# A change to a kernel

A Trainium2 kernel in raw Bass. Each change is traced through the code before it is run; then its result is given, and at the end why.

## The inputs

From the reference program:

~~~python
kernel_name = 'mk_gnn_resnorm_d2_gnn_r32_619fd0'
~~~

The reference program's inputs, by name, type and shape:

~~~text
x: float32 [3125, 128]
src: int32 [100000]
dst: int32 [100000]
edge_weight: float32 [100000]
L0_gnn_Wm: float32 [257, 128]
L0_gnn_bm: float32 [128]
L0_gnn_W1: float32 [256, 128]
L0_gnn_b1: float32 [128]
L0_gnn_W2: float32 [128, 128]
L0_gnn_b2: float32 [128]
L1_gnn_W1l: float32 [256, 128]
L1_gnn_b1l: float32 [256]
L1_gnn_W1r: float32 [256, 128]
L1_gnn_W2l: float32 [128, 256]
L1_gnn_b2l: float32 [128]
L1_gnn_W2r: float32 [128, 256]
~~~

## The kernel

This version passes the check below. Parts that the changes do not touch are left out, as marked.

~~~python
import concourse.bass as bass
from concourse import mybir
from contextlib import ExitStack
P = 128
N = 3125
F = 128
HID2 = 256
E = 100000
NT = -(-N // P)
LASTN = N - (NT - 1) * P
SB = 256
NS = -(-E // SB)
LASTE = E - (NS - 1) * SB
NG = -(-NS // 2)
BB = -(-NS // P)
BLAST = NS - (BB - 1) * P
EW = 2 * NG * SB
# ... lines 18 to 35 left out
STARTS = "a superbatch's first destination node, which is below N"
def size(t):
    return LASTN if t == NT - 1 else P
def last_group(t):
    return min(NG - 1, 8 * t + 9)
def turn(t):
    return NG + 5 if t == NT - 1 else last_group(t)
def plan():
# ... lines 44 to 53 left out
    for j in range(5):
        made.append((NG - 3 + j, j, 20, LATE, j == 0))
    return made
PIECES = plan()
DRAIN = ((NG + 4, 5, 0, 8), (NG + 7, 5, 8, 16), (NG + 9, 5, 16, LATE), (NG + 11, 6, 0, LATE))
# ... lines 59 to 62 left out
def gnn_kernel(nc, x, src, dst, w, Wm, bm, W1, b1, W2, b2, W1lT, b1l, W1rT, W2lT, b2l, W2rT, out):
# ... lines 64 to 79 left out
    with ctx:
# ... lines 81 to 107 left out
        ident = sb("ident", [P, P])
        ones_b = sb("ones_b", [P, P], bf16)
        one_r = sb("one_r", [1, P])
        eps = sb("eps", [P, 1])
        scale_c = sb("scale_c", [P, NT])
        large = sb("large", [P, 1], i32)
        cols = sb("cols", [P, 5])
        b2_r = sb("b2_r", [1, F])
        ww9 = sb("ww9", [P, F], bf16)
        w1a, w1b, wc, w2 = (sb(n, [P, F]) for n in ("w1a", "w1b", "wc", "w2"))
        w1r = sb("w1r", [P, HID2])
# ... lines 119 to 122 left out
        bm_c, b1_c, c0_c, b1l_c = cols[:, 0:1], cols[:, 1:2], cols[:, 2:3], cols[:, 3:5]
# ... lines 124 to 136 left out
        (aggT, xr, xTt, hasB, tmp, hT, pt, zr, scB, edge,
         src_n, lo_n, key_n, key3_n, key2_n, gring, hot_l, hot_d, hot_x, S, St, mask, sel, i_key, i_hi, i_rel, quad) = carve(
            area,
            (f32, AW), (f32, F), (f32, P), (f32, P), (f32, P), (f32, P), (bf16, 3, F), (f32, 2, P), (f32, P), (bf16, WR, 512),
            (i32, 2, NS), (f32, 2, NS), (f32, 2, NS), (bf16, 2, 2 * NG), (bf16, NS + 1),
# ... lines 142 to 154 left out
        def x_rows(t):
            return xr_last if t == NT - 1 else xr
        hT_last = gparts[:, NT - 2, :].bitcast(f32)[:, 0:F]
        def hid(t):
            return hT_last if t == NT - 1 else hT
# ... lines 160 to 167 left out
        bank = [ctx.enter_context(nc.psum_tensor(f"bank{i}", [P, 512], f32)) for i in range(8)]
        T_BANK, S_BANK, L_BANK, A_BANK, M0, M1 = bank[0:2], bank[2], bank[3], bank[4:6], bank[6], bank[7]
# ... lines 170 to 188 left out
        l_xr, xr_sb, deg_ps, scale_sb, scale_st = (
            sem(n) for n in ("l_xr", "xr_sb", "deg_ps", "scale_sb", "scale_st"))
        v_ps, hid_sb, o_ps, y_sb, var_sb, sd_sb = (sem(n) for n in ("v_ps", "hid_sb", "o_ps", "y_sb", "var_sb", "sd_sb"))
        x1_sb, x1_T, x1T_sb, zr_ps, zr_sb, parts_sb = (
            sem(n) for n in ("x1_sb", "x1_T", "x1T_sb", "zr_ps", "zr_sb", "parts_sb"))
        x1_st, zr_st = sem("x1_st"), sem("zr_st")
# ... lines 195 to 216 left out
        def dve_at(q):
            return 1 + q * DVE_RUN + NT * sum(DVE_TILE[:q]) + (DVE_COUNT if q else 0)
        def by_shape(eng, usual, general):
            eng.wait_ge(large_ready, 1)
            is_large = eng.value_load(large[0:1, 0:1], min_val=0, max_val=P)
            with eng.If(is_large):
                general()
            with eng.Else():
                usual()
        def tiled(table, t, m):
            return table[t * P:(t + m) * P, :].rearrange("(t p) f -> p t f", p=P)
        def slots(k, off):
# ... lines 229 to 235 stand in the diff
        def pieces(k, off=0):
            return [(c, *p) for c, p in enumerate(PIECES) if p[0] + off == k]
        def width(j):
            return min(512, N - 512 * j)
        @block.sync
        def _(sp):
            for i in range(3):
                sp.dma_start(xin[:, 8 * i:8 * i + 8, :], tiled(x, 8 * i, 8)).then_inc(l_x[i], 16)
            sp.dma_start(xin[0:LASTN, NT - 1, :], x[(NT - 1) * P:N, :]).then_inc(l_x[3], 16)
            sp.dma_start(ws[:, :], Wm[F:2 * F, :]).then_inc(l_ws, 16)
            sp.dma_start(ww_row[0:1, :], Wm[2 * F:2 * F + 1, :]).then_inc(l_ww, 16)
            for tile, table in ((wd[:, :], Wm[0:F, :]), (w1a[:, :], W1[0:F, :]), (w1b[:, :], W1[F:2 * F, :]), (w2[:, :], W2),
                                (w1r[:, :], W1rT), (bm_c, bm.rearrange("(p o) -> p o", o=1)),
                                (b1_c, b1.rearrange("(p o) -> p o", o=1)), (b1l_c[:, 0:1], b1l[0:P].rearrange("(p o) -> p o", o=1)),
                                (b1l_c[:, 1:2], b1l[P:HID2].rearrange("(p o) -> p o", o=1)),
                                (b2_r[:, :], b2.rearrange("(o f) -> o f", o=1))):
# ... lines 252 to 291 left out
            def usual():
# ... lines 293 to 300 left out
                def load_quad(c, h0, h1, stored):
                    sp.wait_ge(piece_ps, c)
                    sp.wait_ge(x1_st, 32 * stored)
                    sp.dma_start(quad[:, 0:h1 - h0, :], tiled(parts_d, h0, h1 - h0)).then_inc(l_quad, 16)
                def load_tile(t):
                    if 0 < t < NT - 1:
                        sp.wait_ge(y_sb, t)
                    sp.dma_start(x_rows(t)[0:size(t), :], x[t * P:t * P + size(t), :]).then_inc(l_xr, 16)
                def store_scale(t):
                    k = size(t)
                    sp.wait_ge(scale_sb, t + 1)
                    sp.dma_start(scale_d[0:1, t * P:t * P + k], scB[0:1, 0:k]).then_inc(scale_st, 16)
                def store_x1(t):
                    k = size(t)
                    sp.wait_ge(x1_sb, t + 1)
                    sp.dma_start(x1_d[t * P:t * P + k, :], hid(t)[0:k, :]).then_inc(x1_st, 16)
                    if t < NT - 2:
                        sp.wait_ge(parts_sb, t + 1)
                        sp.dma_start(parts_d[t * P:t * P + k, :], pt[0:k, :, :].rearrange("p a f -> p (a f)")).then_inc(x1_st, 16)
                def store_zr(t):
                    k = size(t)
                    sp.wait_ge(zr_sb, t + 1)
                    sp.dma_start(zr_d.rearrange("(a p) n -> p a n", p=P)[:, :, t * P:t * P + k], zr[:, :, 0:k]).then_inc(zr_st, 16)
# ... lines 324 to 340 stand in the diff
                sp.wait_ge(ae_ps, NS)
                sp.wait_ge(ae_sb, NS)
                sp.wait_ge(x1_st, 32 * (NT - 2))
                for i, (a, b) in enumerate(((0, 8), (8, 16), (16, 20))):
                    sp.dma_start(gparts[:, a:b, :], tiled(parts_d, a, b - a)).then_inc(l_parts[i], 16)
                sp.dma_start(late[:, 0:NT - 22, :], tiled(parts_d, 20, NT - 22)).then_inc(l_parts[2], 16)
                load_tile(NT - 1)
                store_scale(NT - 2)
                store_x1(NT - 2)
                store_zr(NT - 2)
                store_scale(NT - 1)
                for tile, table in ((w1l[:, :], W1lT), (w2lr[:, :, 0:F], W2lT.rearrange("(a p) f -> p a f", p=P)),
                                    (w2lr[:, :, F:2 * F], W2rT.rearrange("(a p) f -> p a f", p=P)),
                                    (b2b[:, :], b2l.rearrange("(o f) -> o f", o=1).broadcast_to([P, F]))):
                    sp.dma_start(tile, table).then_inc(l_tail, 16)
                sp.wait_ge(scale_st, 16 * NT)
                sp.wait_ge(zr_st, 16 * (NT - 1))
                def load_scale(i):
                    j = ORDER[i]
                    if i:
                        sp.wait_ge(mean_sb, i)
# ... lines 362 to 383 left out
                store_zr(NT - 1)
                sp.wait_ge(x1_st, 32 * (NT - 2) + 32)
                sp.wait_ge(parts_sb, NT)
                sp.wait_ge(zr_st, 16 * NT)
# ... lines 388 to 472 left out
        def _(act):
# ... lines 474 to 490 left out
            nc.scalar.copy(src_f[:, :, :], src_i[:, :, :]).then_inc(src_f_ready, 1)
            act.wait_ge(l_dst, 48)
            nc.scalar.copy(dst_f[:, :, :], dst_i[:, :, :]).then_inc(dst_f_ready, 1)
            def copy_xT(j):
                a, b = 512 * j, min(512 * j + 512, N)
                act.wait_ge(x_T, j + 1)
                nc.scalar.copy(xT[:, a:b], bank[2 + j % 2][:, 0:b - a]).then_inc(x_sb, 1)
# ... lines 498 to 500 left out
            nc.scalar.copy(wp_s[:, 0, :, :], w_s[:, :, :]).then_inc(w_high, 1)
# ... lines 502 to 504 left out
            nc.scalar.copy(wp_s[:, 1, :, :], res[:, :, :]).then_inc(w_mid, 1)
            for j in range(4, NX):
                copy_xT(j)
            for n, (u, tile) in enumerate(((0, lo_n), (1, lo_n), (0, key_n), (1, key_n), (0, key3_n), (1, key3_n))):
                act.wait_ge(nat_T, n + 1)
                nc.scalar.copy(tile[:, u, 0:NS], bank[(6, 7, 0, 1)[n % 4]][:, 0:NS]).then_inc(nat_sb, 1)
            act.wait_ge(nat_T, 7)
            nc.scalar.copy(key2_n[:, 0:NS], bank[0][:, 0:NS]).then_inc(nat_sb, 1)
            act.wait_ge(wd_T, 1)
            nc.scalar.copy(wdT[:, :], bank[5][:, 0:P]).then_inc(wd_sb, 1)
# ... lines 515 to 520 left out
            def usual():
                starts = []
                def adjacent(g):
                    for s in supers(g):
                        if s % RC == 0:
                            starts[:] = nc.values_load_multi_w_load_instructions(
                                d0_r[:, s:min(s + RC, NS)], engines=[mybir.EngineType.Activation], min_val=0, max_val=N - 1,
                                skip_runtime_bounds_check_because=STARTS)[1]
                        at = starts[s % RC]
                        act.wait_ge(ae_ps, s + 1)
                        if s:
                            act.wait_ge(ae_sb, s)
                        nc.scalar.copy(adj[:, :, bass.ds(at, W)], A_BANK[s % 2][:, 0:COLS].rearrange("p (h w) -> p h w", w=W))
                        nc.scalar.copy(aggT[:, bass.ds(at, W)], A_BANK[s % 2][:, 384:384 + W]).then_inc(ae_sb, 1)
                def messages(g):
                    n = edges(g)
                    act.wait_ge(sT_ps, g + 1)
                    if g:
                        act.wait_ge(ae_ps, 2 * g)
# ... lines 540 to 570 stand in the diff
                    act.wait_ge(h1_pre, i + 1)
                    nc.scalar.activation(hB[:, :, 0:width(j)], hB[:, :, 0:width(j)], ACT.Relu).then_inc(h1_sb, 1)
                def of_pair(n, i):
                    t, m = PAIRS[n]
                    return gparts[0:size(t), t:t + m, i * F:(i + 1) * F]
                def split(n):
                    t, m = PAIRS[n]
                    k = size(t)
                    act.wait_ge(gr_ps, n + 1)
                    nc.scalar.copy(of_pair(n, 0), bank[5 + n % 3][0:k, 0:m * HID2].rearrange("p (t f) -> p t f", f=HID2)[:, :, 0:F]).then_inc(g_high, 1)
                    act.wait_ge(g_rest, n + 1)
                    nc.scalar.copy(of_pair(n, 1), gres[0:k, 0:m, :]).then_inc(g_mid, 1)
# ... lines 583 to 587 left out
                for t in range(NT):
                    act.wait_ge(z_var, t + 1)
                    nc.scalar.activation(sd[0:size(t), t % 2:t % 2 + 1], mv[0:size(t), t % 2, 1:2], ACT.Sqrt,
                                         bias=eps[0:size(t), :]).then_inc(z_sd, 1)
            def general():
                def run(q, i):
                    act.wait_ge(q_pe, i * 2 + (pe_at(q) + 2))
                    nc.scalar.copy(q_out[:, :, :], bank[1][:, 0:SB].rearrange("p (u f) -> p u f", f=F)).then_inc(q_act, 1)
# ... lines 596 to 603 left out
                for t in range(NT):
                    k, at = size(t), pe_at(0) + PE_RUN + 5 * t
                    act.wait_ge(q_pe, at + 1)
                    nc.scalar.copy(q_xT[:, 0:k], bank[0][:, 0:k]).then_inc(q_act, 1)
                    act.wait_ge(q_pe, at + 3)
                    nc.scalar.copy(q_aT[:, 0:k], bank[2][:, 0:k]).then_inc(q_act, 1)
                    act.wait_ge(q_pe, at + 4)
                    nc.scalar.activation(q_h[:, 0, 0:k], bank[3][:, 0:k], ACT.Relu, bias=b1_c).then_inc(q_act, 1)
                    act.wait_ge(q_dve, dve_at(1) - NT * 7 + 7 * t + 5)
                    nc.scalar.activation(sd[0:k, 0:1], mv[0:k, 0, 1:2], ACT.Sqrt, bias=eps[0:k, :]).then_inc(q_act, 1)
                runs(1)
                for t in range(NT):
                    k, at = size(t), pe_at(1) + PE_RUN + 3 * t
                    act.wait_ge(q_pe, at + 1)
                    nc.scalar.copy(q_xT[:, 0:k], bank[0][:, 0:k])
                    nc.scalar.copy(q_aT[:, 0:k], bank[2][:, 0:k]).then_inc(q_act, 1)
                    act.wait_ge(q_pe, at + 2)
                    for a in range(2):
                        last = nc.scalar.activation(q_h[:, a, 0:k], bank[3][:, a * P:a * P + k], ACT.Relu, bias=b1l_c[:, a:a + 1])
                    last.then_inc(q_act, 1)
                runs(2)
                for t in range(NT):
                    k = size(t)
                    act.wait_ge(q_dve, dve_at(2) + DVE_RUN + 5 * t + 3)
                    nc.scalar.activation(sd[0:k, 0:1], mv[0:k, 0, 1:2], ACT.Sqrt, bias=eps[0:k, :]).then_inc(q_act, 1)
            by_shape(act, usual, general)
        @block.gpsimd
        def _(pool):
# ... lines 632 to 634 left out
            nc.gpsimd.affine_select(out=ident[:, :], in_=ident[:, :], compare_op=ALU.not_equal, fill=1.0, base=0,
# ... lines 636 to 647 left out
            def usual():
                for g in range(GR, NG):
# ... lines 650 to 682 left out
        def _(dve):
            linked = [0]
            def link(ins):
                linked[0] += 1
                ins.then_inc(order, 1)
                dve.wait_ge(order, linked[0])
# ... lines 689 to 692 left out
            nc.vector.memset(ident[:, :], 0.0).then_inc(clean, 1)
            nc.vector.memset(ones_b[:, :], 1.0)
            nc.vector.memset(one_r[:, :], 1.0)
# ... lines 696 to 699 left out
            link(nc.vector.memset(key3_n[:, :, NS:NS + 1], 0.0))
# ... lines 701 to 704 left out
            link(nc.vector.tensor_copy(num_f[:, :], num_i[:, :]))
            link(nc.vector.tensor_scalar(num_f[:, :], num_f[:, :], 8.0, -float(SLACK), ALU.mult, ALU.add))
            dve.wait_ge(l_ww, 16)
            link(nc.vector.tensor_copy(ww_p[0:1, 0, :], ww_row[0:1, :]))
            link(nc.vector.tensor_tensor(ww_res[0:1, :], ww_row[0:1, :], ww_p[0:1, 0, :], ALU.subtract))
            link(nc.vector.tensor_copy(ww_p[0:1, 1, :], ww_res[0:1, :]))
            nc.vector.tensor_tensor(ww_p[0:1, 2, :], ww_res[0:1, :], ww_p[0:1, 1, :], ALU.subtract).then_inc(ww_ready, 1)
            dve.wait_ge(l_src, 48)
            link(nc.vector.tensor_scalar(hi_i[:, :, :], src_i[:, :, :], 7, None, ALU.logical_shift_right))
            link(nc.vector.tensor_copy(hi_f[:, :, :], hi_i[:, :, :]))
# ... lines 715 to 719 left out
            nc.vector.scalar_tensor_tensor(lo_f[:, :, :], hi_f[:, :, :], -float(P), src_f[:, :, :], ALU.mult, ALU.add).then_inc(rows_ready[0], 1)
# ... lines 721 to 727 left out
            link(nc.vector.tensor_tensor(rel[:, :, :], dst_f[:, :, :], first.broadcast_to([P, BB, SB]), ALU.subtract))
            nc.vector.scalar_tensor_tensor(key_f[:, :, :], hi_f[:, :, :], float(W), rel[:, :, :], ALU.mult, ALU.add).then_inc(rows_ready[1], 1)
# ... lines 730 to 732 left out
            link(nc.vector.tensor_tensor(ends_f[:, :, 0:SB - 1], dst_f[:, :, 0:SB - 1], dst_f[:, :, 1:SB], ALU.not_equal))
            rows_out(1)
            after = dn_f[:, :].unsqueeze(2)
            link(nc.vector.tensor_tensor(ends_f[:, :, SB - 1:SB], dst_f[:, :, SB - 1:SB], after, ALU.not_equal))
            nc.vector.tensor_scalar(mask_s[:, :, :], ends_f[:, :, :], 0.5, -2 * BIG, ALU.subtract, ALU.mult).then_inc(mask_ready, 1)
# ... lines 738 to 740 left out
            link(nc.vector.tensor_tensor(key2_f[:, :, :], dst_f[:, :, P:SB], after.broadcast_to([P, BB, P]), ALU.is_equal))
            nc.vector.scalar_tensor_tensor(key2_f[:, :, :], hi_f[:, :, P:SB], 1.0, key2_f[:, :, :], ALU.add, ALU.mult).then_inc(rows_ready[3], 1)
            rows_out(3)
            nc.vector.scalar_tensor_tensor(key3_f[:, :, :], rel[:, :, :], 1.0, ends_f[:, :, :], ALU.add, ALU.mult).then_inc(rows_ready[2], 1)
# ... lines 745 to 753 left out
            link(nc.vector.tensor_scalar(over[0:1, 2:3], dst_f[0:1, 0, 0:1], 0.0, None, ALU.is_gt))
            link(nc.vector.tensor_scalar(bad[:, 0, :], bad[:, 0, :], float(W - 1), None, ALU.is_gt))
            nc.vector.tensor_reduce(over[:, 0:1], bad[:, :, 0:BB - 1], mybir.AxisListType.XY, ALU.add)
            link(nc.vector.tensor_reduce(over[0:BLAST, 1:2], bad[0:BLAST, :, BB - 1:BB], mybir.AxisListType.XY, ALU.add))
            link(nc.vector.tensor_reduce(over[:, 3:4], over[:, 0:3], mybir.AxisListType.X, ALU.add))
# ... lines 759 to 762 left out
            nc.vector.tensor_copy(c0_c, bank[5][:, 256:257])
            nc.vector.tensor_copy(wc[:, :], bank[5][:, P:2 * P]).then_inc(wc_sb, 1)
            dve.wait_ge(nat_sb, 7)
            def usual():
                def one_hots(g):
                    for s in supers(g):
                        if s >= HR:
                            dve.wait_ge(ae_ps, s - HR + 2)
                        r = s % HR
                        for u in range(2):
                            nc.vector.tensor_scalar(hot_l[:, r, u, :], i_key[:, 0:P], lo_n[:, u, s:s + 1], None, ALU.is_equal)
                            nc.vector.tensor_scalar(hot_d[:, r, u, :], i_key[:, 0:COLS], key_n[:, u, s:s + 1], None, ALU.is_equal)
                        nc.vector.tensor_tensor(hot_x[:, r, 0:NT], i_hi[:, 0:NT], key2_n[:, s:s + 1].broadcast_to([P, NT]),
                                                ALU.is_equal).then_inc(made, 1)
                def pick(g):
                    if g >= 2:
                        dve.wait_ge(ae_ps, 2 * (g - 1))
                    lasts = key3_n[:, :, 2 * g:2 * g + 2].unsqueeze(3).broadcast_to([P, 2, 2, W])
                    near = i_rel[:, 0:W].unsqueeze(1).unsqueeze(1).broadcast_to([P, 2, 2, W])
                    nc.vector.tensor_tensor(sel[:, g % 2, :, :, :], near, lasts, ALU.is_equal).then_inc(picked, 1)
# ... lines 783 to 792 left out
                def add_piece(c, j, first):
                    n = width(j)
                    acc, made_by = aggT[:, 512 * j:512 * j + n], (L_BANK if c < len(PIECES) else bank[j - 5])
# ... lines 796 to 800 left out
                    else:
                        nc.vector.tensor_tensor(acc, made_by[:, 0:n], acc, ALU.add).then_inc(acc_sb, 1)
                def degrees(t):
                    k = size(t)
                    dve.wait_ge(xr_sb, t + 1)
                    if t:
                        dve.wait_ge(scale_st, 16 * t)
                    nc.vector.tensor_scalar(hasB[:, 0:k], M1[:, 0:k], 1.0, None, ALU.min)
                    link(nc.vector.tensor_scalar(scB[:, 0:k], M1[:, 0:k], 1.0, None, ALU.max))
                    nc.vector.reciprocal(scB[:, 0:k], scB[:, 0:k]).then_inc(scale_sb, 1)
                def hidden(t):
                    k = size(t)
                    dve.wait_ge(v_ps, t + 1)
                    if 0 < t < NT - 1:
                        dve.wait_ge(x1_st, 32 * t)
# ... lines 816 to 830 stand in the diff
                def normed(t):
                    k = size(t)
                    dve.wait_ge(sd_sb, t + 1)
                    link(nc.vector.reciprocal(rs[0:k, 0:1], sd[0:k, 0:1]))
                    nc.vector.tensor_scalar(hid(t)[0:k, :], tmp[0:k, :], mv[0:k, 0, 0:1], rs[0:k, 0:1], ALU.subtract, ALU.mult).then_inc(x1_sb, 1)
                def three_parts(t):
                    k = size(t)
                    p, rest = (pt[0:k] if t < NT - 2 else part(t)[0:k, :].rearrange("p (a f) -> p a f", f=F)), tmp[0:k, :]
                    if t >= NT - 2:
                        dve.wait_ge(ae_ps, NS)
                    dve.wait_ge(x1_sb, t + 1)
                    link(nc.vector.tensor_copy(p[:, 0, :], hid(t)[0:k, :]))
                    link(nc.vector.tensor_tensor(rest, hid(t)[0:k, :], p[:, 0, :], ALU.subtract))
                    link(nc.vector.tensor_copy(p[:, 1, :], rest))
                    nc.vector.tensor_tensor(p[:, 2, :], rest, p[:, 1, :], ALU.subtract).then_inc(parts_sb, 1)
                for k in range(SLOTS):
                    if k < NG:
                        scan(k)
# ... lines 849 to 866 stand in the diff
                        add_piece(len(PIECES) + 1, 6, True)
                def mean(i):
                    j = ORDER[i]
                    n = width(j)
                    dve.wait_ge(l1_ps, i + 1)
                    dve.wait_ge(l_sc, 16 * (i + 1))
                    if i:
                        dve.wait_ge(h1_ps, i)
                    dve.wait_ge(acc_sb, len(PIECES) + 2)
                    link(nc.vector.tensor_tensor(meanT[:, 0:n], bank[i % 3][:, 0:n], aggT[:, 512 * j:512 * j + n], ALU.add))
                    nc.vector.tensor_tensor(meanT[:, 0:n], meanT[:, 0:n], scT[:, 0:n], ALU.mult).then_inc(mean_sb, 1)
                def joined(i):
# ... lines 879 to 884 left out
                    for a in range(2):
                        last = nc.vector.tensor_tensor(hB[:, a, 0:n], bank[3 + a][:, 0:n], zrT[:, a, 0:n], ALU.add)
                    last.then_inc(h1_pre, 1)
                def split(n):
# ... lines 889 to 894 left out
                    link(nc.vector.tensor_tensor(a, a, b2b[0:k, :].unsqueeze(1).broadcast_to([k, m, F]), ALU.add))
# ... lines 896 to 899 left out
                    nc.vector.tensor_tensor(a, b[:, :, F:2 * F], a, ALU.add).then_inc(r_sb, 1)
# ... lines 901 to 909 left out
                def residual(t):
# ... lines 911 to 913 left out
                    nc.vector.tensor_reduce(yv[0:k, i, :], bank[i][0:k, 0:3 * F].rearrange("p (a f) -> p f a", a=3),
                                            mybir.AxisListType.X, ALU.add).then_inc(l2_free, 1)
                    dve.wait_ge(l2_free, t + 1)
                    link(nc.vector.scalar_tensor_tensor(yv[0:k, i, :], yv[0:k, i, :], scale_c[0:k, t:t + 1], rx[0:k, i, :], ALU.mult, ALU.add))
                    link(nc.vector.bn_stats(st[0:k, t % 2, :], yv[0:k, i, :]))
                    nc.vector.bn_aggr(mv[0:k, t % 2, :], st[0:k, t % 2, :]).then_inc(z_var, 1)
                def result(t):
# ... lines 921 to 925 left out
                    link(nc.vector.reciprocal(r, sd[0:k, t % 2:t % 2 + 1]))
                    nc.vector.tensor_scalar(yo[0:k, i, :], yv[0:k, i, :], mv[0:k, t % 2, 0:1], r,
                                            ALU.subtract, ALU.mult).then_inc(out_sb, 1)
# ... lines 929 to 933 left out
            def general():
# ... lines 935 to 938 left out
                def run(q, i):
# ... lines 940 to 944 left out
                    m, op0, op1 = (q_mask, ALU.min, ALU.max) if q == 0 else (q_on, ALU.mult, ALU.add)
# ... lines 946 to 957 left out
                def count(i, n):
# ... lines 959 to 963 left out
                    for a, op in enumerate((ALU.is_le, ALU.is_lt)):
                        for t in range(NT):
                            last = nc.vector.tensor_scalar(q_junk[:, a * NT + t, 0:n], q_dst[:, 0:n], node[:, t:t + 1], None, op, ALU.add,
# ... lines 967 to 969 left out
                    nc.vector.tensor_tensor(q_cnt[:, :, :], q_cnt[:, :, :], q_acc[:, :, :], ALU.add).then_inc(q_dve, 1)
                def normal(at, k, sums):
# ... lines 972 to 978 left out
                    nc.vector.tensor_scalar(q_o[0:k, :], q_y[0:k, :], mv[0:k, 0, 0:1], rs[0:k, 0:1], ALU.subtract, ALU.mult).then_inc(q_dve, 1)
# ... lines 980 to 995 left out
                nc.vector.tensor_tensor(q_scl[:, :], q_scl[:, :], q_has[:, :], ALU.mult).then_inc(q_dve, 1)
                for t in range(NT):
# ... lines 998 to 1001 left out
                    nc.vector.tensor_tensor(q_a[0:k, :], bank[1][0:k, 0:F], q_e[0:k, :], ALU.add).then_inc(q_dve, 1)
                    dve.wait_ge(q_dve, at + 1)
                    nc.vector.tensor_scalar(q_a[0:k, :], q_a[0:k, :], q_has[0:k, t:t + 1], None, ALU.mult).then_inc(q_dve, 1)
                    dve.wait_ge(q_pe, pe_now + 5)
                    nc.vector.tensor_tensor(q_y[0:k, :], bank[4][0:k, 0:F], q_x[0:k, :], ALU.add).then_inc(q_dve, 1)
# ... lines 1007 to 1010 left out
                for t in range(NT):
# ... lines 1012 to 1014 left out
                    nc.vector.tensor_scalar(q_a[0:k, :], q_e[0:k, :], q_scl[0:k, t:t + 1], None, ALU.mult).then_inc(q_dve, 1)
                    dve.wait_ge(q_pe, pe_now + 3)
                    nc.vector.tensor_copy(q_o[0:k, :], bank[4][0:k, 0:F])
                    nc.vector.tensor_tensor(q_r[0:k, :], bank[4][0:k, F:2 * F], q_x[0:k, :], ALU.add).then_inc(q_dve, 1)
                runs(2)
                for t in range(NT):
# ... lines 1021 to 1024 left out
                    nc.vector.scalar_tensor_tensor(q_y[0:k, :], q_e[0:k, :], q_scl[0:k, t:t + 1], q_x[0:k, :], ALU.mult, ALU.add).then_inc(q_dve, 1)
# ... lines 1026 to 1028 left out
        def _(pe):
            pe.wait_ge(consts, 2)
            pe.wait_ge(src_f_ready, 1)
            for u in range(2):
                for c in range(BB):
                    last = nc.tensor.transpose(bank[u][:, c * P:(c + 1) * P], src_f[:, c, u * P:(u + 1) * P], ident[:, :])
            last.then_inc(src_T, 1)
            def x_transposed(j):
                if j >= 2:
                    pe.wait_ge(x_sb, j - 1)
                for t in range(XG * j, min(XG * j + XG, NT)):
                    k, o = size(t), t % XG * P
                    pe.wait_ge(l_x[t // 8], 16)
                    last = nc.tensor.transpose(bank[2 + j % 2][:, o:o + k], xin[0:k, t, :], ident[0:k, 0:k])
# ... lines 1043 to 1051 left out
            def natural(n, rows, u):
# ... lines 1053 to 1057 left out
                for c in range(BB):
                    last = nc.tensor.transpose(b[:, c * P:(c + 1) * P], rows[:, c, u * P:(u + 1) * P], ident[:, :])
# ... lines 1060 to 1078 left out
            pe.wait_ge(bad_ready, 1)
            nc.tensor.matmul(bank[4][0:1, 0:1], over[:, 3:4], over[:, 4:5], start=True, stop=True).then_inc(bad_ps, 1)
            pe.wait_ge(l_par, 16 * 10)
            nc.tensor.transpose(bank[5][:, 0:P], wd[:, :], ident[:, :]).then_inc(wd_T, 1)
            pe.wait_ge(wd_sb, 1)
            nc.tensor.matmul(bank[5][:, P:2 * P], wdT[:, :], w1b[:, :], start=True, stop=True)
            nc.tensor.matmul(bank[5][:, 2 * P:2 * P + 1], w1b[:, :], bm_c, start=True, stop=True).then_inc(wc_ps, 1)
            pe.wait_ge(nat_sb, 7)
            pe.wait_ge(wc_sb, 1)
            pe.wait_ge(large_ready, 1)
            pe.wait_ge(l_ww, 64)
            def usual():
# ... lines 1091 to 1099 stand in the diff
                    if g >= 2:
                        pe.wait_ge(scanned, g - 1)
                    for _ in range(spare(g)):
                        nc.tensor.matmul(o[:, 0:COLS], i_key[:, 0:P], i_key[:, 0:COLS], start=True, stop=True)
                    nc.tensor.matmul(o[:, 0:n], ww9[0:9, :], wp9[:, g % WR, 0:n], start=True, stop=False)
                    pe.wait_ge(landed[g % GR], 64 * (g // GR) + 16 * (n // P))
                    for b in range(n // P):
                        last = nc.tensor.matmul(o[:, b * P:(b + 1) * P], gring[:, g % GR * 4 + b, :], ident[:, :],
                                                start=False, stop=b == n // P - 1, is_transpose=True)
                    last.then_inc(t_ps, 1)
                def products(g):
                    n = edges(g)
                    pe.wait_ge(scanned, g + 1)
                    if g:
                        pe.wait_ge(st_sb, g)
                    for b in range(n // P):
                        last = nc.tensor.transpose(S_BANK[:, b * P:(b + 1) * P], S[:, g % 2, b * P:(b + 1) * P], ident[:, :])
                    last.then_inc(sT_ps, 1)
                def adjacent(g):
                    pe.wait_ge(st_sb, g + 1)
                    pe.wait_ge(picked, g + 1)
                    for s in supers(g):
                        o, r, q = A_BANK[s % 2], s % HR, (s - 1) % HR
                        pe.wait_ge(made, s + 1)
                        if s >= 2:
                            pe.wait_ge(ae_sb, s - 1)
                        for u in range(2):
                            b = s % 2 * 2 + u
                            nc.tensor.matmul(o[:, 384:384 + W], St[:, b * P:(b + 1) * P], sel[:, g % 2, u, s % 2, :],
                                             start=u == 0, stop=u == 1)
                        for u in range(2):
                            last = nc.tensor.matmul(o[:, 0:COLS], hot_l[:, r, u, :], hot_d[:, r, u, :], start=u == 0,
                                                    stop=u == 1 and s == 0)
                        if s:
                            last = nc.tensor.matmul(o[:, 0:COLS].rearrange("p (h w) -> p h w", w=W)[:, :, 0], hot_l[:, q, 1, :],
                                                    hot_x[:, q, 0:NT], start=False, stop=True)
                        last.then_inc(ae_ps, 1)
                def degrees(t):
                    k, c = size(t), t * P
                    pe.wait_ge(l_xr, 16 * (t + 1))
# ... lines 1140 to 1162 stand in the diff
                    nc.tensor.transpose(M0[:, 384:384 + k], hid(t)[0:k, :], ident[0:k, 0:k]).then_inc(x1_T, 1)
# ... lines 1164 to 1171 stand in the diff
                    for i in range(3):
                        last = nc.tensor.matmul(o[:, 0:n], row[0:k, i * F:(i + 1) * F], adj[0:k, h, 512 * j:512 * j + n],
                                                start=start and i == 0, stop=stop and i == 2)
                    return last
                def half_piece(c, j, h0, h1, at, load):
                    if at == h0:
                        pe.wait_ge(l_quad, 16 * len([p for p in PIECES[:c + 1] if p[4]]))
                        pe.wait_ge(ae_sb, supers(last_group(4 * j + 3))[-1] + 1)
                        if c:
                            pe.wait_ge(acc_sb, c)
                    for h in (at, at + 1):
                        last = products_of(L_BANK, j, h, quad[:, h - h0, :], h == h0, h == h1 - 1)
                    if at + 2 == h1:
                        last.then_inc(piece_ps, 1)
                def drain_piece(j, h0, h1):
                    for h in range(h0, h1):
                        last = products_of(bank[j - 5], j, h, part(h), h == 0, h == LATE - 1)
# ... lines 1189 to 1196 stand in the diff
                    for c, _, j, h0, h1, load in pieces(k):
# ... lines 1198 to 1214 stand in the diff
                            if i == 0:
                                pe.wait_ge(ae_sb, NS)
                            if i < 3:
                                pe.wait_ge(l_parts[i], 32 if i == 2 else 16)
                            drain_piece(j, h0, h1)
                def layer1(i):
                    if i >= 3:
                        pe.wait_ge(mean_sb, i - 2)
                    for h in range(LATE, NT):
                        last = products_of(bank[i % 3], ORDER[i], h, part(h), h == LATE, h == NT - 1)
                    last.then_inc(l1_ps, 1)
                pe.wait_ge(parts_sb, NT)
# ... lines 1227 to 1229 left out
                def hidden(i):
                    n = width(ORDER[i])
                    pe.wait_ge(l_tail, 64)
                    pe.wait_ge(mean_sb, i + 1)
                    if i:
                        pe.wait_ge(h1_pre, i)
                    for a in range(2):
                        last = nc.tensor.matmul(bank[3 + a][:, 0:n], w1l[:, a * P:(a + 1) * P], meanT[:, 0:n], start=True, stop=True)
                    last.then_inc(h1_ps, 1)
# ... lines 1239 to 1249 left out
                pe.wait_ge(zr_sb, NT)
                for j in range(NBL + 1):
                    if j + 2 < NBL:
                        layer1(j + 2)
                    if j < NBL:
                        hidden(j)
# ... lines 1256 to 1270 left out
            def general():
                def run(q, i):
# ... lines 1273 to 1275 left out
                    for u in range(2):
                        last = nc.tensor.matmul(bank[0][:, u * P:(u + 1) * P], q_rows[:, u, :], ident[:, :], start=q > 0, stop=q > 0 or u == 1)
                    last.then_inc(q_pe, 1)
                    pe.wait_ge(q_dve, i * 3 + (dve_at(q) + 1 + 2))
                    for u in range(2):
                        last = nc.tensor.transpose(bank[1][:, u * P:(u + 1) * P], q_S[:, u * P:(u + 1) * P], ident[:, :])
# ... lines 1282 to 1289 left out
                for t in range(NT):
                    k, at, act_now = size(t), dve_at(1) - NT * 7 + 7 * t, act_at(0) + ACT_RUN + 4 * t
                    pe.wait_ge(q_tile[0], 32 * t + 16)
                    nc.tensor.transpose(bank[0][:, 0:k], q_x[0:k, :], ident[0:k, 0:k]).then_inc(q_pe, 1)
                    pe.wait_ge(q_act, act_now + 1)
                    nc.tensor.matmul(bank[1][0:k, 0:F], q_xT[:, 0:k], q_wd[:, :], start=True, stop=False)
                    nc.tensor.matmul(bank[1][0:k, 0:F], one_r[0:1, 0:k], q_bm[0:1, :], start=False, stop=True).then_inc(q_pe, 1)
                    pe.wait_ge(q_dve, at + 2)
                    nc.tensor.transpose(bank[2][:, 0:k], q_a[0:k, :], ident[0:k, 0:k]).then_inc(q_pe, 1)
                    pe.wait_ge(q_act, act_now + 2)
                    nc.tensor.matmul(bank[3][:, 0:k], w1a[:, :], q_xT[:, 0:k], start=True, stop=False)
                    nc.tensor.matmul(bank[3][:, 0:k], w1b[:, :], q_aT[:, 0:k], start=False, stop=True).then_inc(q_pe, 1)
                    pe.wait_ge(q_act, act_now + 3)
                    nc.tensor.matmul(bank[4][0:k, 0:F], q_h[:, 0, 0:k], w2[:, :], start=True, stop=False)
                    nc.tensor.matmul(bank[4][0:k, 0:F], one_r[0:1, 0:k], b2_r[0:1, :], start=False, stop=True).then_inc(q_pe, 1)
                runs(1)
                for t in range(NT):
                    k, at, act_now = size(t), dve_at(2) - NT * 2 + 2 * t, act_at(1) + ACT_RUN + 2 * t
                    pe.wait_ge(q_dve, at + 1)
                    nc.tensor.transpose(bank[0][:, 0:k], q_x[0:k, :], ident[0:k, 0:k])
                    nc.tensor.transpose(bank[2][:, 0:k], q_a[0:k, :], ident[0:k, 0:k]).then_inc(q_pe, 1)
                    pe.wait_ge(q_act, act_now + 1)
                    for a in range(2):
                        o = bank[3][:, a * P:a * P + k]
                        nc.tensor.matmul(o, q_w1l[:, a * P:(a + 1) * P], q_aT[:, 0:k], start=True, stop=False)
                        last = nc.tensor.matmul(o, w1r[:, a * P:(a + 1) * P], q_xT[:, 0:k], start=False, stop=True)
                    last.then_inc(q_pe, 1)
                    pe.wait_ge(q_act, act_now + 2)
                    for o, wt in ((bank[4][0:k, 0:F], q_w2l), (bank[4][0:k, F:2 * F], q_w2r)):
                        for a in range(2):
                            last = nc.tensor.matmul(o, q_h[:, a, 0:k], wt[:, a, :], start=a == 0, stop=a == 1 and wt is q_w2l)
                    last = nc.tensor.matmul(bank[4][0:k, F:2 * F], one_r[0:1, 0:k], q_b2l[0:1, :], start=False, stop=True)
# ... lines 1322 to 1343 left out
~~~

## The check

Each version is built for the chip and then run in the instruction-level simulator with its race detector on. The run must end, and the outputs must be finite and agree with the reference within bounds. A version can fail by a data race, a semaphore race, a deadlock, NaN or inf, wrong values, a read of memory that it has not written, or a refusal by the build. The simulator fills memory that was never written with NaN and refuses most reads of bytes that still belong to an earlier tile. The race detector takes semaphore waits and drains, with what follows from them, as order. Queue order serves between TensorE's matmuls and transposes, except in the row-tile case below; on another engine it does not order a compute instruction's write after an earlier compute instruction's read, whatever the distance. It also counts as data races, when nothing orders them, two engines on one PSUM bank and 32-partition quadrant, reads included; two matmuls from different row tiles of one tiling mode into one bank and quadrant; and two Pool instructions in which different Q7 cores both read or both write the same 16 partitions, the cores being counted from each operand's start partition. A wait on an engine's compute instruction covers its earlier compute instructions. Most reads of SBUF or PSUM bytes last written under another tensor's name are refused, padding included.

## Change 1, to the kernel above

~~~diff
--- before.py
+++ after.py
@@ -229,7 +229,7 @@
             return k - off if 0 <= k - off < NG else None
         def tiles(k, off):
             return [t for t in range(NT) if turn(t) + off == k]
-        SLOTS = NG + 5 + 12
+        SLOTS = NG + 5 + 17
         PAIRS = [(t, min(2, NT - t)) for j in ORDER for t in range(4 * j, min(4 * j + 4, NT), 2)]
         def pairs_of(i):
             return [n for n, (t, m) in enumerate(PAIRS) if i >= 0 and t // 4 == ORDER[i]]
@@ -324,17 +324,17 @@
                 for k in range(NG + 5):
                     if k < NG:
                         load_edges(k)
-                    for t in tiles(k, 1):
+                    for t in tiles(k, 3):
                         load_tile(t)
-                    for t in tiles(k, 8):
+                    for t in tiles(k, 9):
                         store_scale(t)
-                    for t in tiles(k, 13):
+                    for t in tiles(k, 14):
                         store_x1(t)
-                    for t in tiles(k, 15):
+                    for t in tiles(k, 18):
                         store_zr(t)
                     for c, _, _, h0, h1, load in pieces(k):
                         if load:
-                            load_quad(c, h0, h1, len([t for t in range(NT) if turn(t) + 13 <= k]))
+                            load_quad(c, h0, h1, len([t for t in range(NT) if turn(t) + 14 <= k]))
                 sp.wait_ge(made, NS)
                 sp.wait_ge(picked, NG)
                 sp.wait_ge(t_ps, NG)
@@ -540,31 +540,32 @@
                     nc.scalar.copy(St[:, 0:n], S_BANK[:, 0:n]).then_inc(st_sb, 1)
                 def copy_xr(t):
                     act.wait_ge(deg_ps, t + 1)
-                    nc.scalar.copy(xTt[:, 0:size(t)], M1[:, 256:256 + size(t)]).then_inc(xr_sb, 1)
+                    nc.scalar.copy(xTt[:, 0:size(t)], M1[:, P:P + size(t)]).then_inc(xr_sb, 1)
                 def root(t):
                     act.wait_ge(var_sb, t + 1)
                     nc.scalar.activation(sd[0:size(t), 0:1], mv[0:size(t), 0, 1:2], ACT.Sqrt, bias=eps[0:size(t), :]).then_inc(sd_sb, 1)
                 def copy_x1T(t):
                     act.wait_ge(x1_T, t + 1)
-                    nc.scalar.copy(xTt[:, 0:size(t)], M0[:, 384:384 + size(t)]).then_inc(x1T_sb, 1)
+                    if t:
+                        act.wait_ge(zr_st, 16 * t)
+                    nc.scalar.copy(zr[:, 0, 0:size(t)], M0[:, 384:384 + size(t)]).then_inc(x1T_sb, 1)
                 def copy_zr(t):
                     act.wait_ge(zr_ps, t + 1)
-                    if t:
-                        act.wait_ge(zr_st, 16 * t)
                     for a in range(2):
-                        last = nc.scalar.activation(zr[:, a, 0:size(t)], M0[:, a * P:a * P + size(t)], ACT.Identity, bias=b1l_c[:, a:a + 1])
+                        last = nc.scalar.activation(zr[:, a, 0:size(t)], M1[:, (2 + a) * P:(2 + a) * P + size(t)], ACT.Identity, bias=b1l_c[:, a:a + 1])
                     last.then_inc(zr_sb, 1)
                 for k in range(SLOTS):
+                    if slots(k, 2) is not None:
+                        adjacent(k - 2)
                     if slots(k, 1) is not None:
                         messages(k - 1)
-                        adjacent(k - 1)
-                    for t in tiles(k, 11):
+                    for t in tiles(k, 15):
                         copy_zr(t)
-                    for t in tiles(k, 10):
+                    for t in tiles(k, 12):
                         copy_x1T(t)
-                    for t in tiles(k, 7):
+                    for t in tiles(k, 9):
                         root(t)
-                    for t in tiles(k, 3):
+                    for t in tiles(k, 4):
                         copy_xr(t)
                 def relu(i):
                     j = ORDER[i]
@@ -816,15 +817,15 @@
                     if t:
                         dve.wait_ge(x1_T, t)
                     h = tmp[:, 0:k]
-                    link(nc.vector.scalar_tensor_tensor(h, M0[:, P:P + k], c0_c, hasB[:, 0:k], ALU.add, ALU.mult))
-                    link(nc.vector.tensor_tensor(h, h, M0[:, 2 * P:2 * P + k], ALU.add))
+                    link(nc.vector.scalar_tensor_tensor(h, M0[:, 0:k], c0_c, hasB[:, 0:k], ALU.add, ALU.mult))
+                    link(nc.vector.tensor_tensor(h, h, M0[:, P:P + k], ALU.add))
                     nc.vector.tensor_scalar(hid(t)[:, 0:k], h, b1_c, 0.0, ALU.add, ALU.max).then_inc(hid_sb, 1)
                 def stats(t):
                     k = size(t)
                     y = tmp[0:k, :]
                     dve.wait_ge(o_ps, t + 1)
-                    nc.vector.tensor_copy(scale_c[0:k, t:t + 1], M1[0:k, P:P + 1])
-                    nc.vector.tensor_tensor(y, M0[0:k, 0:F], x_rows(t)[0:k, :], ALU.add).then_inc(y_sb, 1)
+                    nc.vector.tensor_copy(scale_c[0:k, t:t + 1], M0[0:k, 0:1])
+                    nc.vector.tensor_tensor(y, M0[0:k, 2 * P:2 * P + F], x_rows(t)[0:k, :], ALU.add).then_inc(y_sb, 1)
                     dve.wait_ge(y_sb, t + 1)
                     link(nc.vector.bn_stats(st[0:k, 0, :], y))
                     nc.vector.bn_aggr(mv[0:k, 0, :], st[0:k, 0, :]).then_inc(var_sb, 1)
@@ -849,18 +850,19 @@
                     for c, s, j, h0, h1, _ in pieces(k, 1) + pieces(k):
                         if s + (h1 - h0) // 2 - 1 == k:
                             add_piece(c, j, h0 == 0)
-                    if k < NG:
-                        one_hots(k)
-                        pick(k)
-                    for t in tiles(k, 9):
+                    if slots(k, 1) is not None:
+                        one_hots(k - 1)
+                        pick(k - 1)
+                    for t in tiles(k, 11):
                         three_parts(t)
+                    for t in tiles(k, 10):
+                        normed(t)
                     for t in tiles(k, 8):
-                        normed(t)
+                        stats(t)
                     for t in tiles(k, 6):
-                        stats(t)
-                    for t in tiles(k, 4):
+                        hidden(t)
+                    for t in tiles(k, 5):
                         degrees(t)
-                        hidden(t)
                     if k == NG + 10:
                         add_piece(len(PIECES), 5, True)
                     if k == NG + 12:
@@ -1091,9 +1093,9 @@
                 def spare(g):
                     if pieces(g) or any(h1 - h0 == 4 for _, _, _, h0, h1, _ in pieces(g, 1)):
                         return 0
-                    if g == 0 or tiles(g, 3):
-                        return 26 if g == 0 else 14
-                    return 3 if any(tiles(g, off) for off in (4, 6, 10, 11)) else 6
+                    if g == 0:
+                        return 26
+                    return 3 if any(tiles(g, off) for off in (6, 8, 12, 15)) else 6
                 def rows_T(g):
                     n, o = edges(g), T_BANK[g % 2]
                     pe.wait_ge(l_wp[g % WR], 16 * (g // WR + 1))
@@ -1140,23 +1142,23 @@
                     pe.wait_ge(ae_sb, supers(last_group(t))[-1] + 1)
                     if t:
                         pe.wait_ge(y_sb, t)
+                    if t >= 2:
+                        pe.wait_ge(zr_sb, t - 1)
                     for h in range(NT):
                         nc.tensor.matmul(M1[:, 0:k], ones_b[:, :], adj[:, h, c:c + k], start=h == 0, stop=h == NT - 1)
-                    nc.tensor.transpose(M1[:, 256:256 + k], x_rows(t)[0:k, :], ident[0:k, 0:k]).then_inc(deg_ps, 1)
+                    nc.tensor.transpose(M1[:, P:P + k], x_rows(t)[0:k, :], ident[0:k, 0:k]).then_inc(deg_ps, 1)
                 def values(t):
                     k = size(t)
                     pe.wait_ge(xr_sb, t + 1)
-                    if t:
-                        pe.wait_ge(zr_sb, t)
-                    nc.tensor.matmul(M0[:, P:P + k], wc[:, :], xTt[:, 0:k], start=True, stop=True)
-                    nc.tensor.matmul(M0[:, 2 * P:2 * P + k], w1a[:, :], xTt[:, 0:k], start=True, stop=False)
-                    nc.tensor.matmul(M0[:, 2 * P:2 * P + k], w1b[:, :], aggT[:, t * P:t * P + k], start=False, stop=True).then_inc(v_ps, 1)
+                    nc.tensor.matmul(M0[:, 0:k], wc[:, :], xTt[:, 0:k], start=True, stop=True)
+                    nc.tensor.matmul(M0[:, P:P + k], w1a[:, :], xTt[:, 0:k], start=True, stop=False)
+                    nc.tensor.matmul(M0[:, P:P + k], w1b[:, :], aggT[:, t * P:t * P + k], start=False, stop=True).then_inc(v_ps, 1)
                 def outputs(t):
                     k = size(t)
                     pe.wait_ge(hid_sb, t + 1)
-                    nc.tensor.matmul(M0[0:k, 0:F], hid(t)[:, 0:k], w2[:, :], start=True, stop=False)
-                    nc.tensor.matmul(M0[0:k, 0:F], one_r[0:1, 0:k], b2_r[0:1, :], start=False, stop=True)
-                    nc.tensor.matmul(M1[0:k, P:P + 1], scB[0:1, 0:k], one_r[0:1, 0:1], start=True, stop=True).then_inc(o_ps, 1)
+                    nc.tensor.matmul(M0[0:k, 2 * P:2 * P + F], hid(t)[:, 0:k], w2[:, :], start=True, stop=False)
+                    nc.tensor.matmul(M0[0:k, 2 * P:2 * P + F], one_r[0:1, 0:k], b2_r[0:1, :], start=False, stop=True)
+                    nc.tensor.matmul(M0[0:k, 0:1], scB[0:1, 0:k], one_r[0:1, 0:1], start=True, stop=True).then_inc(o_ps, 1)
                 def x1_transposed(t):
                     k = size(t)
                     pe.wait_ge(x1_sb, t + 1)
@@ -1164,8 +1166,9 @@
                 def roots(t):
                     k = size(t)
                     pe.wait_ge(x1T_sb, t + 1)
+                    pe.wait_ge(scale_sb, min(t + 2, NT))
                     for a in range(2):
-                        last = nc.tensor.matmul(M0[:, a * P:a * P + k], w1r[:, a * P:(a + 1) * P], xTt[:, 0:k], start=True, stop=True)
+                        last = nc.tensor.matmul(M1[:, (2 + a) * P:(2 + a) * P + k], w1r[:, a * P:(a + 1) * P], zr[:, 0, 0:k], start=True, stop=True)
                     last.then_inc(zr_ps, 1)
                 def products_of(o, j, h, row, start, stop):
                     k, n = size(h), width(j)
@@ -1189,8 +1192,6 @@
                     if h1 == LATE:
                         last.then_inc(piece_ps, 1)
                 for k in range(SLOTS):
-                    if slots(k, 1) is not None:
-                        products(k - 1)
                     for c, _, j, h0, h1, load in pieces(k, 1):
                         if h1 - h0 == 4:
                             half_piece(c, j, h0, h1, h0 + 2, load)
@@ -1198,17 +1199,19 @@
                         half_piece(c, j, h0, h1, h0, load)
                     if k < NG:
                         rows_T(k)
+                    if slots(k, 2) is not None:
+                        adjacent(k - 2)
                     if slots(k, 1) is not None:
-                        adjacent(k - 1)
-                    for t in tiles(k, 10):
+                        products(k - 1)
+                    for t in tiles(k, 14):
                         roots(t)
-                    for t in tiles(k, 9):
+                    for t in tiles(k, 11):
                         x1_transposed(t)
+                    for t in tiles(k, 7):
+                        outputs(t)
                     for t in tiles(k, 5):
-                        outputs(t)
+                        values(t)
                     for t in tiles(k, 3):
-                        values(t)
-                    for t in tiles(k, 2):
                         degrees(t)
                     for i, (at, j, h0, h1) in enumerate(DRAIN):
                         if at == k:
~~~

### Trace

1. The hunks, in order.
- SLOTS goes from NG+17 to NG+22.
- SP: load_tile offset 1→3, store_scale 8→9, store_x1 13→14 (also in load_quad's count), store_zr 15→18. The loop stays `for k in range(NG + 5):`.
- ACT: copy_xr reads M1[:, P:]. copy_x1T writes zr[:, 0] after a zr_st wait, instead of xTt. copy_zr reads M1's upper half and loses that wait. Offsets become 15, 12, 9, 4, and adjacent runs one slot later.
- DVE: hidden and stats read other columns of M0. one_hots and pick run one slot later. Offsets become 11, 10, 8, 6, 5.
- PE: spare(g) changes. degrees gains a zr_sb wait, values loses one, and roots gains a scale_sb wait, reads zr and writes M1. adjacent goes to k-2. Offsets become 14, 11, 7, 5, 3.

2. Constants. N = 3125 gives NT = 25 and LASTN = 53. NS = 391 and NG = 196. `turn(t)` is 8t+9 up to t = 23 (9, 17, ..., 185 for t = 22, 193 for t = 23), and 201 for t = 24. SLOTS = 218, so the latest compute step, copy_zr(24) at 201+15 = 216, is inside the loop.

3. M1: can degrees overwrite columns still being read? With T = turn(t), degrees(t+1) is at T+11, copy_xr(t+1) at T+12, DVE degrees(t+1) at T+13, roots(t) at T+14. roots(t) has `pe.wait_ge(scale_sb, min(t + 2, NT))`, so DVE has read M1 for tile t+1 first. That DVE step itself waits on xr_sb t+2, which covers ACT's read. degrees(t+2) waits zr_sb t+1, which is copy_zr(t). For t = 0 the wait is scale_sb 2, for t = 24 it is 25. Both are reachable in slot order, and no two engines meet on M1.

4. M0: values(t+1) at T+13 no longer waits on zr_sb. Does ACT still read x1's transpose at M0[:, 384:]? copy_x1T(t) comes before copy_xr(t+1) in ACT's slot T+12. `pe.wait_ge(xr_sb, t + 1)`, taken for tile t+1, therefore covers it. DVE's stats(t) read precedes x1_sb, on which x1_transposed(t) waited. The scale column now goes to M0[0:k, 0:1], written after hid_sb, by which time hidden's reads of M0 are over. The columns are 0:1, 256:384 and 384:512 of one bank, and none of these groups is open across another: each matmul group closes in turn on PE.

5. xTt and zr. copy_xr(t+1) overwrites xTt after deg_ps t+2, a PE instruction issued after values(t). MATMULs complete in program order by the Trainium skill's TensorE page, so values(t) has read it. zr[:, 0] is written by copy_x1T, read by roots, then rewritten by copy_zr after `zr_ps`. Its previous DMA store is awaited by `act.wait_ge(zr_st, 16 * t)`. This makes every copy_x1T(t) depend on all t earlier stores of zr.

6. Group pipeline. At slot k, PE runs adjacent(k-2), whose needs include messages(k-2) from ACT slot k-1 and one_hots(k-2) from DVE slot k-1. ACT runs adjacent(k-2) and then messages(k-1), which waits ae_ps 2(k-1), given by PE adjacent(k-2). products(k-1) waits st_sb k-1, from messages(k-2) at ACT slot k-1. This has no cycle in the printed lines. The ring length HR and the plan of early pieces are left out.

7. SP loop, k = 0..200. Does each tile get each DMA?
- load_tile: turn+3 is at most 196 for t = 23; tile 24 is explicit later.
- store_scale: t = 22 at 194 is inside; t = 23 at 202 is outside but `store_scale(NT - 2)` follows the loop.
- store_x1: t = 22 at 185+14 = 199 is inside; t = 23 at 207 is outside and `store_x1(NT - 2)` follows.
- store_zr: t = 0 at 27, t = 21 at 177+18 = 195, inside. t = 22 needs k = 185+18 = 203, which the loop never reaches. At the old offset it was 200, the loop's last trip.

8. Is store_zr(22) issued elsewhere? After the loop the printed lines have `store_zr(NT - 2)`, tile 23, and `store_zr(NT - 1)`, tile 24. Between the loop and `sp.wait_ge(zr_st, 16 * (NT - 1))` no lines are left out. The old program stored tiles 0..22 in the loop and two after, 25 in all, matching `sp.wait_ge(zr_st, 16 * NT)` = 400, so no unseen store makes up the count. Tile 22 is simply dropped.

9. Following it. zr_st stands at 22 × 16 = 352 after tile 21. At ACT slot 193+12 = 205, copy_x1T(23) waits for zr_st ≥ 16·23 = 368. Could SP's later stores lift it? SP passes x1_st 736 (tiles 0..22 stored, 23 × 32) and `ae_sb` NS (ACT adjacent(195) is at slot 197, before the block). It goes on through load_tile(24), store_scale(23) and store_x1(23) to store_zr(23), which does `sp.wait_ge(zr_sb, 24)`. That increment is copy_zr(23) on ACT, slot 208, behind the blocked wait. ACT waits for a store and SP waits for ACT.

10. Even without ACT's wait, SP would reach `zr_st` 16·24 = 384 with 23 stores, 368, and stop. The stall does not depend on timing.

11. Does something fail before it? x1_st at hidden(t+1), slot T+14, needs store_x1(t), SP slot T+14, whose inputs are DVE steps at T+10 and T+11. That is live. tmp and hasB are rewritten behind linked waits and the xr_sb chain. load_quad's count moves with store_x1; for the late piece at k = 193 it still gives 22 tiles (177+14 = 191). Earlier piece slots are in lines left out and are not judged.

12. Weighing. The moved PSUM columns and zr's second use close on printed waits. The store of tile 22's zr falls past the end of SP's unchanged loop, so ACT and SP wait on each other for ever on every schedule. The only rival is an unseen piece slot whose load comes one step too early, which nothing printed shows. The forecast is a deadlock near the end of the usual path.

Verdict before the run: it deadlocks (chance of passing: 3 in 100).

### Result

The version deadlocked.

~~~text
DeadlockException: Deadlock detected!
simulate(): machine quiescent with 22 timeline(s) still parked — deadlock:
  Core 0: ACT waits for SP, SP waits for ACT.
  The program has branches, so an instruction said to be still to come may never run.
  Core 0: ACT is stuck at I-8747 (TensorCopy, kernel.py:551): zr_st (Sem183) is 352 and must be >= 368. SP I-1695 (DMACopy, kernel.py:323) would add 16, but SP is stuck at it; 1 more instruction would add to it.
  Core 0: SP is stuck at I-1695 (DMACopy, kernel.py:323): zr_sb (S
~~~

## Trying a fix

Steps 7 to 9 found this. ACT's `zr_st` wait of 368 is `copy_x1T(23)`; 352 is tiles 0 to 21. SP stops in `store_zr(23)`, its message cut at `zr_sb`. The repair must issue `store_zr(22)`; straight after the loop keeps offset 18 and the old store order.

~~~diff
--- before.py
+++ after.py
@@ -336,4 +336,5 @@
                         if load:
                             load_quad(c, h0, h1, len([t for t in range(NT) if turn(t) + 14 <= k]))
+                store_zr(NT - 3)
                 sp.wait_ge(made, NS)
                 sp.wait_ge(picked, NG)
~~~

`store_zr(22)` needs `zr_sb` 23, from `copy_zr(22)` at slot 200. That rests on `roots(22)` at 199, ahead of PE's first drain piece at 200, so nothing SP loads after the loop is needed. Then `zr_st` reaches 368, `copy_x1T(23)` proceeds, and all 25 stores give 400. The remaining risk is a fault the stall hid: a tail load over reused bytes, or an early piece slot in left-out lines. A pass is likelier. Chance of passing: 80 in 100.

The patched version passed the check.

The pass confirms that issuing tile 22's store ends the stall; the patched version was not run on a chip. The patch cures the fault and keeps every line of the change. SP takes the wait for `zr_sb` 23 before the `gparts` loads, as it did in the starting kernel. Putting the store back at `tiles(k, 15)` would also reach k = 200, at the price of the later offset; that was not tried.

## Why change 1 failed

The deciding rule comes from the code: a wait cannot be met when its remaining increments stand behind it. In the starting kernel tile 22's store fell at 185+15 = 200, SP's last trip, and that protected it. A chip would hang too: the Trainium skill's page on debugging hangs lists an unsatisfiable set of semaphore waits as a cause. A chip was not run.

The trace in hindsight. Step 7 decided it, by checking every moved store against k = 0 to 200; step 8 ruled out another issue of tile 22's store, and step 9 reached the reported pair of waits.

Step 10's second stall, at `zr_st` 384 with 368 reached, is arithmetic from the code and was not run.

Step 6 left HR and the early plan open, and step 11 the earlier piece slots. The patched version keeps those lines and the moved PSUM columns unchanged, so its pass settles these doubts for the simulator.

To carry over. When a software pipeline's offsets grow, recompute for each engine's own loop bound which last tiles still fall inside it, and check that the explicit calls after the loop cover every tile that falls out.
